# A change to a kernel

A Trainium2 kernel in raw Bass. Each change is traced through the code before it is run; then its result is given, and at the end why.

## The inputs

The reference program's inputs, by name, type and shape:

~~~text
x: float32 [1, 2048, 256]
ctx_1024: float32 [1, 1601, 256]
g_xattn: float32 [1]
g_ffn: float32 [1]
L0_xattn_Wq: float32 [256, 32]
L0_xattn_bq: float32 [32]
L0_xattn_Wk: float32 [256, 32]
L0_xattn_bk: float32 [32]
L0_xattn_Wv: float32 [256, 32]
L0_xattn_bv: float32 [32]
L0_xattn_Wo: float32 [32, 256]
L0_xattn_bo: float32 [256]
L0_ffn_router_w: float32 [256, 8]
L0_ffn_router_b: float32 [8]
L0_ffn_w1: float32 [8, 256, 1024]
L0_ffn_b1: float32 [8, 1024]
L0_ffn_w2: float32 [8, 1024, 256]
L0_ffn_b2: float32 [8, 256]
~~~

## The kernel

This version passes the check below. Parts that the changes do not touch are left out, as marked.

~~~python
from contextlib import ExitStack
import numpy as np
import concourse.bass as bass
from concourse import mybir
F32 = mybir.dt.float32
F32R = mybir.dt.float32r
BF16 = mybir.dt.bfloat16
U16 = mybir.dt.uint16
I32 = mybir.dt.int32
U32 = mybir.dt.uint32
ALU = mybir.AluOpType
ACT = mybir.ActivationFunctionType
AX = mybir.AxisListType
P = 128
S = 2048
D = 256
KEYS = 1601
NH = 8
HD = 4
E = 8
TOPK = 512
FF = 1024
EPS = 1e-5
SCALE = 1.0 / np.sqrt(np.float32(D / NH))
QT = S // P
NC = 4
CT = QT // NC
CW = CT * P
NKT = -(-KEYS // P)
FULLKT = KEYS // P
KREST = KEYS - FULLKT * P
HG = 4
NG = NH // HG
KB = [(0, 512), (512, 512), (1024, 512), (1536, KREST)]
NKB = len(KB) * NG
MAXW = 401
MAXSTEP = 400
QUARTERS = 4
UQ = 2
UW = UQ * P
PARTS = CT // UQ
PER_CHUNK = NG * PARTS
UNITS = NC * PER_CHUNK
TILES = UQ * 2 * QUARTERS
LEAD = 4
PROBS = 6
ROW_V = 28
KROW_M = 24
HALF_BITS = 15
DIGIT = 3
WAYS = 1 << DIGIT
STEPS = HALF_BITS // DIGIT
SPLIT_T = 8
BIG = 4096.0
KD = D // P
NF = FF // P
UP_BANKS = (3, 4, 7)
NT = TOPK // P
PAIRS = NF // 2
LAG = 2
STEPS_F = NF - LAG
DOWN = STEPS_F + NT
C_ID, C_LOW, C_GRP = 0, 128, 256
C_MASK = 384
C_HEAD = 389
C_PT = 391
C_ONE = C_PT + 2 * QT
C_ALL = C_ONE + 128
C_IOTA = C_ALL
C_END = C_IOTA + P
# ... lines 71 to 92 left out
def build(nc, x, ctxt, g_x, g_f, Wq, bq, Wk, bk, Wv, bv, Wo, bo, rw, rb, w1, b1, w2, b2, cf, cdigits, out, x2d):
# ... lines 94 to 101 left out
    with es:
        def sb(name, shape, dt=F32):
            return es.enter_context(nc.sbuf_tensor(name, shape, dt))
        def sem(name):
            return es.enter_context(nc.semaphore(name))
        cst = sb("cst", [P, C_END])
        digits = sb("digits", [P, STEPS, WAYS - 1, E])
        ident = cst[:, C_ID:C_ID + P]
        ident_bf = sb("ident_bf", [P, P], BF16)
# ... lines 111 to 116 left out
        lg = sb("lg", [P, QT, E])
        b1T = sb("b1T", [P, E * NF])
        b2b = sb("b2b", [P, E, D])
        w1raw = sb("w1raw", [P, KD, FF])
        w2raw = sb("w2raw", [P, NF, D])
        w1h = sb("w1h", [P, KD, FF], F32R)
        w1l = sb("w1l", [P, KD, FF], F32R)
        w2h = sb("w2h", [P, NF, D], F32R)
        w2l = sb("w2l", [P, NF, D], F32R)
        arena = ExitStack()
        def ar(name, shape, dt=F32):
            return arena.enter_context(nc.sbuf_tensor(name, shape, dt))
        kpad = ar("kpad", [P, NG, 2, KEYS], BF16)
        vp = ar("vp", [P, NKT, NG, HG, 32])
        qrows = ar("qrows", [P, NG, S], BF16)
# ... lines 132 to 142 left out
        on = ar("on", [P, CT, NG, HG, HD])
# ... lines 144 to 165 left out
        mhalfp = ar("mhalfp", [P, CT])
        b1_sb = ar("b1_sb", [E * NF, P])
        with nc.sbuf_tensor("ctx_sb", [P, NKT, D], F32) as ctx_sb, nc.sbuf_tensor("ctxT", [P, KD, KEYS], F32) as ctxT:
            pass
# ... lines 170 to 174 left out
        toks = sb("toks", [P, NT, D])
        tokh = sb("tokh", [P, KD, TOPK], F32R)
        tokl = sb("tokl", [P, KD, TOPK], F32R)
        hf = sb("hf", [P, 2, TOPK])
        h1h = sb("h1h", [P, NF, TOPK], F32R)
        h1l = sb("h1l", [P, NF, TOPK], F32R)
        onehot = sb("onehot", [P, P, QT], BF16)
        hit = sb("hit", [P, QT, NT], BF16)
# ... lines 183 to 185 left out
        pos_row = sb("pos_row", [P, E * QT], BF16)
        biased = sb("biased", [P, NT, D])
        eo = sb("eo", [P, NT, D])
        rmax = sb("rmax", [P, QT])
        rex = sb("rex", [P, QT, E])
        rsum = sb("rsum", [P, QT])
        score = sb("score", [P, E, QT])
        byt = sb("byt", [P, QT, E])
        bits = sb("bits", [P, 2, QT, E], I32)
        high = sb("high", [P, QT, E], U16)
        rest = sb("rest", [P, 2, QT, E])
        low = sb("low", [P, QT, E], U16)
        ge = sb("ge", [P, WAYS - 1, QT, E], BF16)
        cand = sb("cand", [P, WAYS - 1, E], U16)
        met = sb("met", [P, 2, WAYS, E])
        tops = sb("tops", [P, 2, E])
        gteq = sb("gteq", [P, 2, E * QT], BF16)
        onesw = sb("onesw", [P, 2 * E * QT])
        runs = sb("runs", [P, 2, E, QT])
        offs = sb("offs", [P, 2, E])
        posr = sb("posr", [P, 2, E * QT])
        res = sb("res", [P, E, QT])
        dat = sb("dat", [P, E, QT, 5], BF16)
        gsum = sb("gsum", [P, NT])
        gall = sb("gall", [P, E, NT])
        idx_new = sb("idx_new", [P, NT], U32)
        idx_get = sb("idx_get", [P, NT], U32)
        idx_mid = sb("idx_mid", [P, NT], U32)
        idx_put = sb("idx_put", [P, NT], U32)
        ps = es.enter_context(nc.psum_tensor("ps", [P, 8, 512], F32))
        PV, JOB = 7, 2
        CTX_BANKS = (0, 1, 3, 6)
        job = ps[:, JOB, :]
        s_cst, s_wts, s_gate, s_rwts, s_b1, s_b2 = [sem(n) for n in ("consts_in", "weights_in", "gates_in", "router_in", "b1_in", "b2_in")]
        s_x = [sem(f"x_in{c}") for c in range(NC)]
        s_ctx = [sem(f"ctx_in{c}") for c in range(4)]
        s_zero, s_wrep, s_tg, s_bob, s_bf = [sem(n) for n in ("zeroed", "weights_spread", "tanh_done", "bo_scaled", "consts_cast")]
        s_biasp, s_bias = sem("bias_psum"), sem("bias_ready")
        s_ct, s_ctt, s_ctt1 = sem("ctx_transposed"), sem("ctx_taken_low_half"), sem("ctx_taken_high_half")
        s_kp = sem("k_projected")
        s_v, s_vp = sem("v_transposed"), sem("v_ready")
        s_st1, s_mv1, s_ve1, s_rs1, s_xn = [sem(n) for n in ("ln1_stats", "ln1_mean_var", "ln1_var_eps", "ln1_rstd", "ln1_out")]
        s_st2, s_mv2, s_ve2, s_rs2, s_x2 = [sem(n) for n in ("ln2_stats", "ln2_mean_var", "ln2_var_eps", "ln2_rstd", "ln2_out")]
        s_xb = sem("x_plus_bo")
        s_T, s_Tt, s_Q = sem("xn_transposed"), sem("xn_taken"), sem("q_projected")
        s_xf, s_c1, s_t1, s_c2, s_rows, s_kpad0, s_kpad1 = [sem(n) for n in (
            "qk_biased", "qk_high", "qk_rest", "qk_middle", "qk_rows", "k_padded_group0", "k_padded_group1")]
        s_mm, s_mr, s_nm, s_mhi, s_mp, s_mpl, s_qf = [sem(n) for n in ("max_scores", "max_reduced", "max_negated", "max_high", "max_parts", "max_placed", "q_full")]
        s_sc, s_ex, s_pv, s_o = sem("scores"), sem("probs_ready"), sem("pv_done"), sem("o_taken")
        s_S, s_rec, s_on = sem("o_transposed"), sem("rowsum_inverse"), sem("o_normalised")
        s_N, s_Nt = sem("o_back"), sem("o_back_taken")
        s_W, s_x1, s_X, s_Xt, s_R, s_lg = [sem(n) for n in ("wo_done", "x1_ready", "x2_transposed", "x2T_taken", "router_done", "logits")]
        s_out1, s_x2st = sem("x1_stored"), sem("x2_stored")
        s_b1p, s_b1t = sem("b1_transposed"), sem("b1_ready")
        s_dve = sem("vector_chain")
        s_rd, s_re, s_cmp, s_tot, s_gteq, s_rank = [sem(n) for n in (
            "router_shifted", "router_exp", "compared", "expert_counts", "above_and_equal", "ranks")]
        s_iota = sem("iota_spread")
        s_score, s_dat = sem("router_scores"), sem("score_parts")
        s_gat = [sem(f"rows_gathered{t}") for t in range(NT)]
        s_oh, s_sl, s_slt, s_idx, s_idxt = [sem(n) for n in ("onehots", "slots", "slots_taken", "indices", "indices_taken")]
# ... lines 247 to 255 left out
        def kt_rows(kt):
            return P if kt < FULLKT else KREST
        def at_least(eng, s, n):
            if isinstance(n, int) and n <= 0:
                return
            eng.wait_ge(s, n)
        def apart(eng, s, n):
            at_least(eng, s, n)
            if not isinstance(n, int):
                eng.nop(nofuse=True)
        def unit(u):
            c, r = divmod(u, PER_CHUNK)
            return c, r // PARTS, r % PARTS, r
        def tiles_by(u, i):
            return min(TILES * UNITS, TILES * (u + 1) + TILES * (i + 1 + 2 * LEAD) // (2 * NKT))
        def act_bank(n):
            return n % 3
        def dve_bank(n):
            return 3 + 2 * (n % 2)
        def band(p):
            return slice(64 * p, 64 * p + 64)
        EARLY = tiles_by(0, -1) - TILES
        PLACE = 10
        O_THIS, O_LAST, BACK_AT, WO_AT = (2, 4), (0, 4), (0, 7), (0, 10)
        XN_AT, Q_AT = ((0, 9), (0, 11)), ((1, 3), (1, 6))
        X2_AT, ROUTER_AT = ((2, 6), (2, 8)), (2, 11)
        FIRST_VALUES, FIRST_KEYS, FIRST_QUERIES = (2, 6, 10, 13), (3, 7), 11
        BLOCKS = [("k", j, 0) for j in range(4)] + [("q", 0, 0)] + [("k", j, 1) for j in range(4)] + [("q", 0, 1)]
        def rows_of(c, g):
            return BLOCKS.index(("q", 0, g)) + 1 if c == 0 else NKB + NG * c + g + 1
        def split_rest(eng, op, n, half, w):
            apart(eng, s_rows, n)
            apart(eng, s_c1, n + 1)
            apart(eng, s_xf, n + 1)
            op.tensor_tensor(t1[:, 0:w], xf[:, half, 0:w], c1[:, 0:w], ALU.add).then_inc(s_t1, 1)
        def split_rows(eng, op, n, w, dst):
            apart(eng, s_c2, n + 1)
            op.tensor_tensor(dst, t1[:, 0:w], c2[:, 0:w], ALU.add).then_inc(s_rows, 1)
        @block.sync
        def _(sp):
            sp.sem_inc(s_x2st, 16)
            sp.dma_start(cst[:, :], cf).then_inc(s_cst, 16)
            for t, w in ((wk_sb, Wk), (wq_sb, Wq), (wv_sb, Wv)):
                sp.dma_start(t[:, :, :], w.rearrange("(k p) n -> p k n", p=P)).then_inc(s_wts, 16)
# ... lines 300 to 314 left out
            sp.dma_start(digits[:, :, :], cdigits).then_inc(s_rwts, 16)
            sp.dma_start(b1_sb[:, :], b1.rearrange("e (f p) -> (e f) p", p=P)).then_inc(s_b1, 16)
            sp.dma_start(b2b[:, :, :], b2.rearrange("e h -> (e h)").partition_broadcast(P)).then_inc(s_b2, 16)
            def load_w1(e, half):
                a = FF // 2 * half
                sp.dma_start(w1raw[:, :, a:a + FF // 2], w1_v[:, e, :, a:a + FF // 2]).then_inc(s_w1in[half], 16)
            def load_w2(e, half):
                a = NF // 2 * half
                sp.dma_start(w2raw[:, a:a + NF // 2, :], w2_v[:, e, a:a + NF // 2, :]).then_inc(s_w2in[half], 16)
            for half in range(2):
                load_w1(0, half)
# ... lines 326 to 346 left out
        def _(pool):
# ... lines 348 to 355 left out
            def rstd(c, mv, rs, s_mv, s_ve, s_rs):
                apart(pool, s_mv, c + 1)
                nc.gpsimd.tensor_scalar(rs[:, :], mv[:, :, 1], EPS, None, ALU.add).then_inc(s_ve, 1)
                apart(pool, s_ve, c + 1)
                nc.gpsimd.tensor_tensor(rs[:, :], rs[:, :], mhalfp[:, :], ALU.pow).then_inc(s_rs, 1)
            def add_bo(c):
                apart(pool, s_xn, c + 1)
                nc.gpsimd.tensor_tensor(xs[:, bass.ts(c, CT), :], xs[:, bass.ts(c, CT), :],
                                        bob[:, :].unsqueeze(1).to_broadcast([P, CT, D]), ALU.add).then_inc(s_xb, 1)
            rstd(0, mv1, rstd1, s_mv1, s_ve1, s_rs1)
            for b, (lo, w) in enumerate(KB):
# ... lines 367 to 374 left out
            def ln1_apply(c):
                at_least(pool, s_T, KD * c)
                pool.wait_ge(s_rs1, c + 1)
                for t in range(CT):
                    last = nc.gpsimd.tensor_scalar(xn[:, t, :], xs[:, CT * c + t, :], mv1[:, t, 0:1], rstd1[:, t:t + 1],
                                                   ALU.subtract, ALU.mult)
                last.then_inc(s_xn, 1)
            def ln2_apply(c):
                at_least(pool, s_X, KD * c)
                pool.wait_ge(s_x2st, 16 * (c + 1))
                pool.wait_ge(s_rs2, c + 1)
                for t in range(CT):
                    last = nc.gpsimd.tensor_scalar(x2[:, t, :], xs[:, CT * c + t, :], mv2[:, t, 0:1], rstd2[:, t:t + 1],
                                                   ALU.subtract, ALU.mult)
                last.then_inc(s_x2, 1)
# ... lines 390 to 416 left out
            def gather(e):
                pool.wait_ge(s_idx, e + 1)
                if e > 0:
                    pool.wait_ge(s_tr, KD * e)
                    nc.gpsimd.tensor_copy(idx_get[:, :], idx_new[:, :]).then_inc(s_ig, 1)
                    pool.wait_ge(s_ig, e)
                for t in range(NT):
                    nc.gpsimd.indirect_dma_start(
                        out=toks[:, t, :], out_offset=None, in_=x2d,
                        in_offset=bass.IndirectOffsetOnAxis(ap=idx_get[:, t:t + 1], axis=0)).then_inc(s_gat[t], 16)
            def keep_put(e):
                at_least(pool, s_put, 16 * NT * e)
                apart(pool, s_im, e + 1)
                nc.gpsimd.tensor_copy(idx_put[:, :], idx_mid[:, :]).then_inc(s_ip, 1)
                apart(pool, s_ip, e + 1)
            def keep_mid(e):
                for t in range(NT):
                    pool.wait_ge(s_gat[t], 16 * (e + 1))
                nc.gpsimd.tensor_copy(idx_mid[:, :], idx_get[:, :]).then_inc(s_im, 1)
                apart(pool, s_im, e + 1)
            def scatter(e):
                for t in range(NT):
                    apart(pool, s_eo, NT * e + t + 1)
                    nc.gpsimd.indirect_dma_start(
                        out=out_rows, out_offset=bass.IndirectOffsetOnAxis(ap=idx_put[:, t:t + 1], axis=0),
                        in_=eo[:, t, :], in_offset=None, compute_op=ALU.add).then_inc(s_put, 16)
# ... lines 443 to 463 left out
        def _(act):
            def take(dst, src, s):
                return nc.scalar.activation(dst, src, ACT.Copy).then_inc(s, 1)
            def qk_bias(n, half, kind, g, w, bank, s_ready, cnt_ready):
                col = NG * (kind == "k") + g
                bias = biasqk[:, col:col + 1]
                act.wait_ge(s_ready, cnt_ready)
                at_least(act, s_t1, n)
                if isinstance(n, int) and n < len(BLOCKS):
                    at_least(act, s_v, len([b for b in BLOCKS[:max(n - 1, 0)] if b[0] == "k"]))
                mask = C_MASK + 2 * (kind == "k")
                nc.scalar.activation(c1[:, 0:w], ps[:, bank, 0:w], ACT.Identity, bias=biasneg[:, col:col + 1],
                                     scale=cst[:, mask:mask + 1]).then_inc(s_c1, 1)
                nc.scalar.activation(xf[:, half, 0:w], ps[:, bank, 0:w], ACT.Identity, bias=bias).then_inc(s_xf, 1)
            def take_v(j, g, bank=PV):
                tiles, w = (4, P) if j < 3 else (1, KREST)
                if (j, g) == (0, 0):
                    act.wait_ge(s_zero, 4)
                act.wait_ge(s_v, 4 * g + j + 1)
                for t in range(tiles):
                    last = nc.scalar.activation(vp[0:w, 4 * j + t, g, :, 0:HD],
                                                ps[0:w, bank, P * t:P * t + P].rearrange("p (h r) -> p h r", h=HG)[:, :, ROW_V:], ACT.Copy)
                last.then_inc(s_vp, 1)
            def split_middle(n, kind, w):
                at_least(act, s_rows, n)
                act.wait_ge(s_t1, n + 1)
                mask = C_MASK + 2 * (kind == "k") + 1
                nc.scalar.activation(c2[:, 0:w], t1[:, 0:w], ACT.Copy, scale=cst[:, mask:mask + 1]).then_inc(s_c2, 1)
            act.wait_ge(s_cst, 16)
            nc.scalar.activation(ident_bf[:, :], ident, ACT.Copy).then_inc(s_bf, 1)
            for j in range(4):
                act.wait_ge(s_ct, KD * j + 1)
# ... lines 496 to 513 left out
            def pad_k1(j):
                lo, w = KB[j]
                act.wait_ge(s_rows, 5 + j + 1)
                for b in range(2):
                    last = nc.scalar.activation(kpad[:, 1, b, lo:lo + w], krows[:, j % 2, 0:w], ACT.Copy,
                                                scale=cst[:, C_HEAD + b:C_HEAD + b + 1])
                last.then_inc(s_kpad1, 1)
            taken = [0]
            def next_bank():
                taken[0] += 1
                return act_bank(taken[0] - 1)
# ... lines 525 to 534 left out
            def exp(u, kt, p):
                w = kt_rows(kt)
                step = NKT * u + kt
                act.wait_ge(s_sc, 2 * step + p + 1)
                if p == 0:
                    at_least(act, s_pv, step + 1 - PROBS)
                out_p = probs[0:w, step % PROBS, 2 * p:2 * p + 2, :].rearrange("p h q -> p (h q)")
                nc.scalar.activation(out_p, ps[0:w, next_bank(), :], ACT.Exp, scale=float(SCALE)).then_inc(s_ex, 1)
            def take_o(u):
                c, g, h, r = unit(u)
                act.wait_ge(s_pv, NKT * (u + 1))
                at_least(act, s_S, NG * (c - 1) + g + 1)
                take(osb[:, g, UW * h:UW * h + UW], ps[:, PV, 0:UW], s_o)
            def take_N(c, bank):
                act.wait_ge(s_N, c + 1)
                take(onT[:, :], ps[0:NH * HD, bank, :], s_Nt)
            def take_X(c, k, bank):
                act.wait_ge(s_X, KD * c + k + 1)
                take(x2T[:, k, :], ps[:, bank, :], s_Xt)
            def take_xn(c, k, bank):
                act.wait_ge(s_T, KD * c + k + 1)
                take(xnT[:, k, :], ps[:, bank, :], s_Tt)
# ... lines 557 to 576 left out
            def w1_high(e, pair):
                a = 2 * P * pair
                act.wait_ge(s_w1in[pair // 2], 16 * (e + 1))
                act.wait_ge(s_w1l, PAIRS * (e - 1) + pair + 1)
                take(w1h[:, :, a:a + 2 * P], w1raw[:, :, a:a + 2 * P], s_w1h)
# ... lines 582 to 587 left out
            def rows_high(e):
                for k in range(KD):
                    act.wait_ge(s_tr, KD * e + k + 1)
                    take(tokh[:, k, :], ps[:, 1 + k, :], s_th)
# ... lines 592 to 611 left out
        def _(dve):
            chain = [0]
            def link(ins):
                chain[0] += 1
                ins.then_inc(s_dve, 1)
                dve.wait_ge(s_dve, chain[0])
# ... lines 618 to 644 left out
            def ln_stats(c, src, st, s_st, ts=range(CT)):
                for t in ts:
                    last = nc.vector.bn_stats(st[:, t, :], src(t))
                if t == CT - 1:
                    last.then_inc(s_st, 1)
            def ln_aggr(c, st, mv, s_st, s_mv):
                apart(dve, s_st, c + 1)
                for t in range(CT):
                    last = nc.vector.bn_aggr(mv[:, t, :], st[:, t, :])
                last.then_inc(s_mv, 1)
            def ln_apply(c, src, dst, mv, rs, s_rs, s_done, ts):
                if 0 in ts:
                    dve.wait_ge(s_rs, c + 1)
                for t in ts:
                    last = nc.vector.tensor_scalar(dst[:, t, :], src(t), mv[:, t, 0:1], rs[:, t:t + 1], ALU.subtract, ALU.mult)
                if t == CT - 1:
                    last.then_inc(s_done, 1)
            def xs_tile(c):
                return lambda t: xs[:, bass.ds(CT * c + t, 1), :]
            def ln1_stats(c, ts=range(CT)):
                ln_stats(c, xs_tile(c), stats1, s_st1, ts)
            def ln1_aggr(c):
                ln_aggr(c, stats1, mv1, s_st1, s_mv1)
            def ln1_apply(c, ts=range(CT)):
                if 0 in ts:
                    at_least(dve, s_T, KD * c)
                ln_apply(c, xs_tile(c), xn, mv1, rstd1, s_rs1, s_xn, ts)
            def ln2_stats(c, ts=range(CT)):
                if 0 in ts:
                    apart(dve, s_x1, c + 1)
                ln_stats(c, xs_tile(c), stats2, s_st2, ts)
            def ln2_aggr(c):
                ln_aggr(c, stats2, mv2, s_st2, s_mv2)
            def ln2_apply(c, ts=range(CT)):
                if 0 in ts:
                    dve.wait_ge(s_x2st, 16 * (c + 1))
                ln_apply(c, xs_tile(c), x2, mv2, rstd2, s_rs2, s_x2, ts)
            FIRST2, LAST2 = range(0, CT // 2), range(CT // 2, CT)
            def split(n, half, w, mask, dst):
                split_rest(dve, nc.vector, n, half, w)
                dve.wait_ge(s_t1, n + 1)
                nc.vector.tensor_scalar(c2[:, 0:w], t1[:, 0:w], cst[:, C_MASK + mask + 1:C_MASK + mask + 2], None, ALU.mult).then_inc(s_c2, 1)
                split_rows(dve, nc.vector, n, w, dst)
            dve.wait_ge(s_x[0], 16)
            def take_ctx(j):
                w = KB[j][1]
                dve.wait_ge(s_ct, KD * j + 2)
                nc.vector.tensor_copy(ctxT[:, 1, 512 * j:512 * j + w], ps[:, CTX_BANKS[(KD * j + 1) % 4], 0:w]).then_inc(s_ctt1, 1)
# ... lines 693 to 709 left out
            def next_bank():
                taken[0] += 1
                return dve_bank(taken[0] - 1)
            def max_tile(n):
                u, j = divmod(n, TILES)
                t, a, kq = j // (2 * QUARTERS), j // QUARTERS % 2, j % QUARTERS
                dve.wait_ge(s_mm, n + 1)
                b = next_bank()
                nc.vector.tensor_reduce(mquart[:, t, a, :, kq], ps[:, b:b + 2, 0:MAXW], AX.X, ALU.max).then_inc(s_mr, 1)
                if j == TILES - 1:
                    max_parts(u)
            def max_parts(u):
                dve.wait_ge(s_mr, TILES * (u + 1))
                nc.vector.tensor_reduce(nmax[:, :, :].rearrange("p t (b a) -> p t a b", a=2), mquart[:, :, :, :, :], AX.X, ALU.max,
                                        negate=True).then_inc(s_nm, 1)
                dve.wait_ge(s_nm, u + 1)
                at_least(dve, s_mpl, u)
                nc.vector.tensor_copy(mparts[:, :, :, KROW_M], nmax[:, :, :]).then_inc(s_mhi, 1)
                dve.wait_ge(s_mhi, u + 1)
                nc.vector.tensor_tensor(mparts[:, :, :, KROW_M + 1], nmax[:, :, :], mparts[:, :, :, KROW_M], ALU.subtract).then_inc(s_mp, 1)
            def q_full(u):
                c, g, h, r = unit(u)
                dve.wait_ge(s_mpl, u + 1)
                at_least(dve, s_sc, 2 * NKT * (u + 1 - PER_CHUNK))
                a = CW * c + UW * h
                nc.vector.tensor_tensor(qfull[:, g, UW * h:UW * h + UW], ps[:, next_bank(), 0:UW], qrows[:, g, a:a + UW], ALU.add).then_inc(s_qf, 1)
            def normalise(c, g, bank):
                n = NG * c + g
                sums = ps[:, bank, :].rearrange("p (t h r) -> p t h r", t=CT, h=HG)
                dve.wait_ge(s_S, n + 1)
                nc.vector.reciprocal(rec[:, :, :], sums[:, :, :, HD]).then_inc(s_rec, 1)
                if g == 0:
                    at_least(dve, s_N, c)
                dve.wait_ge(s_rec, n + 1)
                nc.vector.tensor_tensor(on[:, :, g, :, :], sums[:, :, :, 0:HD],
                                        rec[:, :, :].unsqueeze(3).to_broadcast([P, CT, HG, HD]), ALU.mult).then_inc(s_on, 1)
            def residual(c, bank):
                dve.wait_ge(s_W, c + 1)
                dve.wait_ge(s_xb, c + 1)
                rows = xs[:, CT * c:CT * c + CT, :]
                nc.vector.scalar_tensor_tensor(rows, ps[:, bank:bank + 2, :].rearrange("p b (t d) -> p (b t) d", d=D), tg[:, 0:1], rows,
                                               ALU.mult, ALU.add).then_inc(s_x1, 1)
            def w1_low(e, pair):
                a = 2 * P * pair
                dve.wait_ge(s_w1h, PAIRS * e + pair + 1)
                nc.vector.tensor_tensor(w1l[:, :, a:a + 2 * P], w1raw[:, :, a:a + 2 * P],
                                        w1h[:, :, a:a + 2 * P].bitcast(F32), ALU.subtract).then_inc(s_w1l, 1)
            def w2_split(e, pair):
                f, n = 2 * pair, PAIRS * e + pair + 1
                dve.wait_ge(s_w2in[pair // 2], 16 * (e + 1))
                dve.wait_ge(s_dn, DOWN * (e - 1) + (DOWN if pair == PAIRS - 1 else f + 2))
                nc.vector.tensor_copy(w2h[:, f:f + 2, :], w2raw[:, f:f + 2, :]).then_inc(s_w2h, 1)
                dve.wait_ge(s_w2h, n)
                nc.vector.tensor_tensor(w2l[:, f:f + 2, :], w2raw[:, f:f + 2, :],
                                        w2h[:, f:f + 2, :].bitcast(F32), ALU.subtract).then_inc(s_w2l, 1)
            def take_L(c, bank):
                dve.wait_ge(s_R, c + 1)
                nc.vector.tensor_tensor(lg[:, CT * c:CT * c + CT, :], ps[:, bank, 0:CT * E].rearrange("p (t e) -> p t e", e=E),
                                        rbb[:, :].unsqueeze(1).to_broadcast([P, CT, E]), ALU.add).then_inc(s_lg, 1)
            dve.wait_ge(s_zero, 2)
            for n in range(TILES):
# ... lines 771 to 790 left out
                        normalise(c, 0, next_bank())
                    if c > 0 and (r, kt) == O_LAST:
                        normalise(c - 1, 1, next_bank())
                    if c > 0 and (r, kt) == WO_AT:
                        residual(c - 1, next_bank())
                    if c > 0 and r == 1 and kt == 1:
                        ln2_stats(c - 1, FIRST2)
                    if c > 0 and r == 1 and kt == 2:
                        ln2_stats(c - 1, LAST2)
                    if c > 0 and r == 1 and kt == 3:
                        ln2_aggr(c - 1)
                    if c > 0 and (r, kt) == ROUTER_AT:
                        take_L(c - 1, next_bank())
                    if c + 1 < NC and r == 0 and kt == 0:
                        dve.wait_ge(s_x[c + 1], 16)
                        ln1_stats(c + 1, FIRST2)
                    if c + 1 < NC and r == 0 and kt == 1:
                        ln1_stats(c + 1, LAST2)
                    if c + 1 < NC and r == 0 and kt == 2:
                        ln1_aggr(c + 1)
            c = NC - 1
            nc.vector.tensor_copy(low_bf[:, :], cst[:, C_LOW:C_LOW + P])
            nc.vector.tensor_copy(ones_bf[:, :], cst[:, C_ONE:C_ONE + P])
            nc.vector.tensor_copy(iota_b[:, :], cst[:, C_IOTA:C_IOTA + P])
            normalise(c, 1, 3)
            residual(c, 5)
            ln2_stats(c)
            ln2_aggr(c)
            ln2_apply(c)
            dve.wait_ge(s_b1p, 1)
            nc.vector.tensor_copy(b1T[:, :], ps[:, PV, 0:E * NF]).then_inc(s_b1t, 1)
            take_L(c, 2)
            dve.wait_ge(s_lg, NC)
            dve.wait_ge(s_out1, 16 * NC)
            dve.wait_ge(s_x2st, 16 * (NC + 1))
            link(nc.vector.tensor_reduce(rmax[:, :], lg[:, :, :], AX.X, ALU.max))
            nc.vector.tensor_tensor(rex[:, :, :], lg[:, :, :], rmax[:, :].unsqueeze(2).to_broadcast([P, QT, E]),
                                    ALU.subtract).then_inc(s_rd, 1)
            nc.vector.memset(met[:, 0, 0, :], 0.0)
            nc.vector.memset(onesw[:, :], 1.0)
            dve.wait_ge(s_re, 1)
            link(nc.vector.tensor_reduce(rsum[:, :], rex[:, :, :], AX.X, ALU.add))
            link(nc.vector.reciprocal(rsum[:, :], rsum[:, :]))
            link(nc.vector.tensor_tensor(byt[:, :, :], rex[:, :, :], rsum[:, :].unsqueeze(2).to_broadcast([P, QT, E]), ALU.mult))
            byt_bits = byt[:, :, :].bitcast(I32)
            link(nc.vector.tensor_scalar(bits[:, 0, :, :], byt_bits, HALF_BITS, None, ALU.logical_shift_right))
            link(nc.vector.tensor_copy(high[:, :, :], bits[:, 0, :, :]))
            def search_step(n, src, thr_to):
                m = met[:, n % 2, :, :]
                link(nc.vector.tensor_tensor(cand[:, :, :], digits[:, n % STEPS, :, :],
                                             m[:, 0, :].unsqueeze(1).to_broadcast([P, WAYS - 1, E]), ALU.add))
                for a, b in ((0, SPLIT_T), (SPLIT_T, QT)):
                    nc.vector.tensor_tensor(ge[:, :, a:b, :], src[:, a:b, :].unsqueeze(1).to_broadcast([P, WAYS - 1, b - a, E]),
                                            cand[:, :, :].unsqueeze(2).to_broadcast([P, WAYS - 1, b - a, E]), ALU.is_ge).then_inc(s_cmp, 1)
                beside_counts(n)
                dve.wait_ge(s_tot, n + 1)
                link(nc.vector.scalar_tensor_tensor(m[:, 1:, :], ps[:, 1, 0:(WAYS - 1) * E].rearrange("p (w e) -> p w e", e=E), float(TOPK),
                                                    cand[:, :, :], ALU.is_ge, ALU.mult))
                link(nc.vector.tensor_reduce(thr_to, m.rearrange("p w e -> p e w"), AX.X, ALU.max))
            def beside_counts(n):
                if n == 0:
# ... lines 852 to 854 left out
                if n == 2:
                    link(nc.vector.tensor_scalar(rest[:, 0, :, :], bits[:, 1, :, :], 1.0, None, ALU.add))
                if n == STEPS - 1:
                    link(nc.vector.memset(met[:, STEPS % 2, 0, :], 1.0))
                if n == STEPS:
                    nc.vector.tensor_copy(dat[:, :, :, 0:2], cst[:, C_PT:C_PT + 2 * QT].rearrange("p (t j) -> p t j", j=2)
                                          .unsqueeze(1).to_broadcast([P, E, QT, 2]))
                if n == STEPS + 1:
                    link(nc.vector.memset(onesw[:, :].rearrange("p (n t) -> p n t", t=QT)[:, :, 0], 0.0))
            for n in range(STEPS):
                search_step(n, high, met[:, (n + 1) % 2, 0, :] if n < STEPS - 1 else tops[:, 0, :])
            def by_t(a):
                return a.unsqueeze(1).to_broadcast([P, QT, E])
            link(nc.vector.tensor_tensor(rest[:, 1, :, :], high[:, :, :], by_t(tops[:, 0, :]), ALU.subtract))
            link(nc.vector.scalar_tensor_tensor(rest[:, 1, :, :].rearrange("p t e -> p (t e)"), rest[:, 1, :, :].rearrange("p t e -> p (t e)"),
                                                float(1 << 16), rest[:, 0, :, :].rearrange("p t e -> p (t e)"), ALU.mult, ALU.add))
            link(nc.vector.tensor_scalar(low[:, :, :], rest[:, 1, :, :], 0.0, 65535.0, ALU.max, ALU.min))
            for n in range(STEPS, 2 * STEPS):
                search_step(n, low, met[:, (n + 1) % 2, 0, :] if n < 2 * STEPS - 1 else tops[:, 1, :])
            for j, op in enumerate((ALU.is_gt, ALU.is_equal)):
                nc.vector.tensor_tensor(gteq[:, j, :].rearrange("p (e t) -> p t e", t=QT), low[:, :, :], by_t(tops[:, 1, :]), op).then_inc(s_gteq, 1)
# ... lines 876 to 881 left out
            link(nc.vector.tensor_tensor(runs[:, :, :, :].rearrange("p j e t -> p (j e) t"),
                                         runs[:, :, :, :].rearrange("p j e t -> p (j e) t"),
                                         offs[:, :, :].rearrange("p j e -> p (j e)").unsqueeze(2).to_broadcast([P, 2 * E, QT]), ALU.add))
            link(nc.vector.scalar_tensor_tensor(posr[:, :, :].rearrange("p j n -> p (j n)"), runs[:, :, :, :].rearrange("p j e t -> p (j e t)"),
                                                BIG + 1.0, ge_flat, ALU.subtract, ALU.mult))
# ... lines 887 to 891 left out
            def onehots(e, q):
                if q == 0:
                    at_least(dve, s_sl, e)
                a, n = NT * q, QT * e + NT * q
                nc.vector.tensor_tensor(onehot[:, :, a:a + NT], iota_x[:, :, a:a + NT],
                                        pos_row[:, n:n + NT].unsqueeze(1).to_broadcast([P, P, NT]), ALU.is_equal).then_inc(s_oh, 1)
            def hits(e):
                at_least(dve, s_sl, e)
                nc.vector.tensor_tensor(hit[:, :, :], pos_tile[:, QT * e:QT * e + QT].unsqueeze(2).to_broadcast([P, QT, NT]),
                                        iota_b[:, 0:NT].unsqueeze(1).to_broadcast([P, QT, NT]), ALU.is_equal).then_inc(s_hit, 1)
                dve.wait_ge(s_hit, e + 1)
                nc.vector.tensor_tensor(dat_hit[:, :, :, :], dat[:, e, :, :].unsqueeze(2).to_broadcast([P, QT, NT, 5]),
                                        hit[:, :, :].unsqueeze(3).to_broadcast([P, QT, NT, 5]), ALU.mult).then_inc(s_dh, 1)
            ch = chain[0]
            def slots(e):
                dve.wait_ge(s_sl, e + 1)
                got = ps[:, 0, 0:5 * NT].rearrange("p (t j) -> p t j", j=5)
                if e > 1:
                    dve.wait_ge(s_ig, e - 1)
                with nc.allow_low_precision(reason="the sum of two whole numbers below 2048 is exact"):
                    nc.vector.tensor_reduce((idx_get if e == 0 else idx_new)[:, :], got[:, :, 0:2], AX.X, ALU.add).then_inc(s_idx, 1)
                nc.vector.tensor_reduce(gsum[:, :], got[:, :, 2:5], AX.X, ALU.add).then_inc(s_slt, 1)
                dve.wait_ge(s_slt, e + 1)
                nc.vector.tensor_scalar(gall[:, e, :], gsum[:, :], tg[:, 1:2], None, ALU.mult)
            def rows_low(e):
                for k in range(KD):
                    dve.wait_ge(s_th, KD * e + k + 1)
                    nc.vector.tensor_tensor(tokl[:, k, :], ps[:, 1 + k, :], tokh[:, k, :].bitcast(F32), ALU.subtract).then_inc(s_tl, 1)
# ... lines 920 to 951 left out
        def _(pe):
# ... lines 953 to 957 left out
            def k_project(j, g, bank):
                lo, w = KB[j]
                pe.wait_ge(s_ctt, 4 if g else j + 1)
                pe.wait_ge(s_ctt1, 4 if g else j + 1)
                for k in range(KD):
                    last = mm(ps[:, bank, 0:w], wkr[:, k, g, :], ctxT[:, k, lo:lo + w], start=(k == 0), stop=(k == KD - 1))
                last.then_inc(s_kp, 1)
            def transpose_v(j, g, bank=PV):
                n = BLOCKS.index(("k", j, g))
                tiles, w = (4, P) if j < 3 else (1, KREST)
                pe.wait_ge(s_xf, n + 1)
                if g == 0:
                    at_least(pe, s_vp, j)
                for t in range(tiles):
                    last = nc.tensor.transpose(ps[0:w, bank, P * t:P * t + P], xf[:, n % 2, P * t:P * t + w], ident)
                last.then_inc(s_v, 1)
            def transpose_xn(c, k, bank):
                pe.wait_ge(s_xn, c + 1)
                for t in range(CT):
                    last = nc.tensor.transpose(ps[:, bank, P * t:P * t + P], xn[:, t, P * k:P * k + P], ident)
                last.then_inc(s_T, 1)
            def q_project(c, g, bank):
                pe.wait_ge(s_Tt, KD * (c + 1))
                for k in range(KD):
                    last = mm(ps[:, bank, :], wqr[:, k, g, :], xnT[:, k, :], start=(k == 0), stop=(k == KD - 1))
                last.then_inc(s_Q, 1)
# ... lines 984 to 1010 left out
            def next_act(reader):
                n = len(act_readers)
                if n >= 3:
                    pe.wait_ge(*act_readers[n - 3])
                act_readers.append(reader)
                return act_bank(n)
            def next_dve(reader):
                n = len(dve_readers)
                if n >= 2:
                    pe.wait_ge(*dve_readers[n - 2])
                dve_readers.append(reader)
                return dve_bank(n)
# ... lines 1023 to 1038 left out
            def place_max(u):
                pe.wait_ge(s_mp, u + 1)
                bank = next_dve((s_qf, u + 1))
                for t in range(UQ):
                    last = mm(ps[:, bank, P * t:P * t + P], mparts[:, t, :, :].rearrange("p h r -> p (h r)"), ident_bf[:, :], start=True, stop=True)
                last.then_inc(s_mpl, 1)
            def scores(u, kt, p):
                c, g, h, r = unit(u)
                w = kt_rows(kt)
                bank = next_act((s_ex, 2 * (NKT * u + kt) + p + 1))
                for b in range(2):
                    last = mm(ps[0:w, bank, UW * b:UW * b + UW], kpad[band(p), g, b, P * kt:P * kt + w],
                              qfull[band(p), g, UW * h:UW * h + UW], start=True, stop=True)
                last.then_inc(s_sc, 1)
            def pv(u, kt):
                c, g, h, r = unit(u)
                w = kt_rows(kt)
                step = NKT * u + kt
                pe.wait_ge(s_ex, 2 * (step + 1))
                if kt == 0:
                    at_least(pe, s_o, u)
                for hh in range(HG):
                    last = mm(ps[32 * hh:32 * hh + 32, PV, 0:UW], vp[0:w, kt, g, hh, :], probs[0:w, step % PROBS, hh, :],
                              start=(kt == 0), stop=(kt == NKT - 1))
                last.then_inc(s_pv, 1)
            def transpose_o(c, g, bank):
                pe.wait_ge(s_o, PER_CHUNK * c + PARTS * (g + 1))
                for t in range(CT):
                    last = nc.tensor.transpose(ps[:, bank, P * t:P * t + P], osb[:, g, P * t:P * t + P], ident)
                last.then_inc(s_S, 1)
            def transpose_back(c, bank):
                pe.wait_ge(s_on, NG * (c + 1))
                for t in range(CT):
                    last = nc.tensor.transpose(ps[0:NH * HD, bank, P * t:P * t + P],
                                               on[:, t, :, :, :].rearrange("p g h d -> p (g h d)"), ident)
                last.then_inc(s_N, 1)
            def wo(c, bank):
                pe.wait_ge(s_Nt, c + 1)
                for t in range(CT):
                    last = mm(ps[:, bank + t // 2, D * (t % 2):D * (t % 2) + D], onT[:, P * t:P * t + P], wo_sb[:, :], start=True, stop=True)
                last.then_inc(s_W, 1)
            def transpose_x2(c, k, bank):
                pe.wait_ge(s_x2, c + 1)
                for t in range(CT):
                    last = nc.tensor.transpose(ps[:, bank, P * t:P * t + P], x2[:, t, P * k:P * k + P], ident)
                last.then_inc(s_X, 1)
            def router(c, bank):
                pe.wait_ge(s_Xt, KD * (c + 1))
                for t in range(CT):
                    for k in range(KD):
                        last = mm(ps[:, bank, E * t:E * t + E], x2T[:, k, P * t:P * t + P], rw_sb[:, k, :], start=(k == 0), stop=(k == KD - 1))
                last.then_inc(s_R, 1)
            k_project(0, 1, next_act((s_xf, 6)))
# ... lines 1092 to 1111 left out
            for u in range(UNITS):
# ... lines 1113 to 1116 left out
                for kt in range(NKT):
# ... lines 1118 to 1124 left out
                        pv(u, kt - 2)
                    elif u > 0:
                        pv(u - 1, NKT - 2 + kt)
                    if kt == PLACE and u + 1 < UNITS:
                        place_max(u + 1)
                    if (r, kt) == O_THIS:
                        transpose_o(c, 0, next_dve((s_on, NG * c + 1)))
                    if c > 0 and (r, kt) == O_LAST:
                        transpose_o(c - 1, 1, next_dve((s_on, NG * c)))
                    if c > 0 and (r, kt) == BACK_AT:
                        transpose_back(c - 1, next_act((s_Nt, c)))
                    if c > 0 and (r, kt) == WO_AT:
                        wo(c - 1, next_dve((s_x1, c)))
                    if c + 1 < NC and (r, kt) in XN_AT:
                        k = XN_AT.index((r, kt))
                        transpose_xn(c + 1, k, next_act((s_Tt, KD * (c + 1) + k + 1)))
                    if c + 1 < NC and (r, kt) in Q_AT:
                        k = Q_AT.index((r, kt))
                        q_project(c + 1, k, next_act((s_xf, NKB + NG * (c + 1) + k + 1)))
                    if c > 0 and (r, kt) in X2_AT:
                        k = X2_AT.index((r, kt))
                        transpose_x2(c - 1, k, next_act((s_Xt, KD * (c - 1) + k + 1)))
                    if c > 0 and (r, kt) == ROUTER_AT:
                        router(c - 1, next_dve((s_lg, c)))
            c = NC - 1
            for k in range(NKT - 2, NKT):
                pv(UNITS - 1, k)
            pe.wait_ge(s_ex, 2 * NKT * UNITS)
            for sem_n in dve_readers[-2:]:
                pe.wait_ge(*sem_n)
            transpose_o(c, 1, 3)
            pe.wait_ge(s_b1, 16)
            nc.tensor.transpose(ps[:, PV, 0:E * NF], b1_sb[:, :], cst[0:E * NF, C_ID:C_ID + E * NF]).then_inc(s_b1p, 1)
            transpose_back(c, 4)
            wo(c, 5)
            for k in range(KD):
                transpose_x2(c, k, k)
            router(c, 2)
            for n in range(2 * STEPS):
                for t in range(QT):
                    if t % SPLIT_T == 0:
                        pe.wait_ge(s_cmp, 2 * n + t // SPLIT_T + 1)
                    last = mm(ps[:, 1, 0:(WAYS - 1) * E], ones_bf[:, :], ge[:, :, t, :], start=(t == 0), stop=(t == QT - 1))
                last.then_inc(s_tot, 1)
            pe.wait_ge(s_gteq, 2)
            mm(ps[:, 3, 0:2 * P], low_bf[:, :], gteq[:, :, :].rearrange("p j n -> p (j n)"), start=True, stop=False, skip_group_check=True)
            mm(ps[:, 3, P:2 * P], ones_bf[:, :], gteq[:, 0, :], start=False, stop=True, skip_group_check=True).then_inc(s_rank, 1)
            pe.wait_ge(s_dat, 4)
            def fill_slots(e):
                pe.wait_ge(s_dh, e + 1)
                at_least(pe, s_slt, e)
                for t in range(QT):
                    if t % NT == 0:
                        pe.wait_ge(s_oh, QT // NT * e + t // NT + 1)
                    last = mm(ps[:, 0, 0:5 * NT], onehot[:, :, t], dat_hit[:, t, :, :].rearrange("p s j -> p (s j)"),
                              start=(t == 0), stop=(t == QT - 1))
                last.then_inc(s_sl, 1)
            def transpose_rows(e):
                at_least(pe, s_tl, KD * e)
                for t in range(NT):
                    pe.wait_ge(s_gat[t], 16 * (e + 1))
                    for k in range(KD):
                        last = nc.tensor.transpose(ps[:, 1 + k, P * t:P * t + P], toks[:, t, P * k:P * k + P], ident)
                        if t == NT - 1:
                            last.then_inc(s_tr, 1)
            fill_slots(0)
            fill_slots(1)
            transpose_rows(0)
            def up(e, f):
                n = NF * e + f
                pe.wait_ge(s_w1h, PAIRS * e + f // 2 + 1)
                pe.wait_ge(s_w1l, PAIRS * e + f // 2 + 1)
                at_least(pe, s_hf, n - 2)
                terms = [(w, r, k) for k in range(KD) for w, r in ((w1h, tokh), (w1l, tokh), (w1h, tokl))]
                for m, (w, r, k) in enumerate(terms):
                    if f == 0:
                        pe.wait_ge(s_tl if r is tokl else s_th, KD * e + k + 1)
                    last = mm(ps[:, UP_BANKS[f % 3], :], w[:, k, P * f:P * f + P], r[:, k, :], start=(m == 0), stop=(m == len(terms) - 1))
                last.then_inc(s_W1, 1)
            def down(e, f, t):
                out_t = ps[:, 5 + t // 2, D * (t % 2):D * (t % 2) + D]
                for m, (h, w) in enumerate(((h1h, w2h), (h1h, w2l), (h1l, w2h))):
                    last = mm(out_t, h[:, f, P * t:P * t + P], w[:, f, :], start=(f == 0 and m == 0 and t % 2 == 0),
                              stop=(f == NF - 1 and m == 2), skip_group_check=True)
                return last
            def down_ready(e, f):
                pe.wait_ge(s_w2h, PAIRS * e + f // 2 + 1)
                pe.wait_ge(s_w2l, PAIRS * e + f // 2 + 1)
                pe.wait_ge(s_hl, NF * e + f + 1)
            for e in range(E):
                for f in range(NF):
                    up(e, f)
                    if f == NF - 1 and e + 1 < E:
                        transpose_rows(e + 1)
                    if f >= LAG:
                        down_ready(e, f - LAG)
                        if f == LAG:
                            at_least(pe, s_bi, NT * e)
                        for t in range(NT):
                            last = down(e, f - LAG, t)
                        last.then_inc(s_dn, 1)
                    if f == NF - 2 and e + 2 < E:
                        fill_slots(e + 2)
                for f in range(NF - LAG, NF):
                    down_ready(e, f)
                for t in range(NT):
                    for f in range(NF - LAG, NF):
                        last = down(e, f, t)
                    last.then_inc(s_dn, 1)
INS = ["x", "ctx_1024", "g_xattn", "g_ffn", "L0_xattn_Wq", "L0_xattn_bq", "L0_xattn_Wk", "L0_xattn_bk", "L0_xattn_Wv",
       "L0_xattn_bv", "L0_xattn_Wo", "L0_xattn_bo", "L0_ffn_router_w", "L0_ffn_router_b", "L0_ffn_w1", "L0_ffn_b1",
       "L0_ffn_w2", "L0_ffn_b2"]
def kernel(**inputs):
    import concourse.bacc as bacc
    from concourse.bass_utils import run_bass_kernel_spmd
    nc = bacc.Bacc("TRN2", target_bir_lowering=False, num_devices=1)
    arrays = {f"in_{n}": np.ascontiguousarray(inputs[n]) for n in INS}
    arrays["in_consts"], arrays["in_digits"] = constants()
    args = [nc.dram_tensor(n, a.shape, mybir.dt.from_np(a.dtype), kind="ExternalInput").ap() for n, a in arrays.items()]
    out = nc.dram_tensor("out", (1, S, D), F32, kind="ExternalOutput").ap()
    x2d = nc.dram_tensor("x2_rows", (S, D), F32, kind="Internal").ap()
    build(nc, *args, out, x2d)
    r = run_bass_kernel_spmd(nc, [arrays], core_ids=[0])
    return r.results[0]["out"]
~~~

## The check

Each version is built for the chip and then run in the instruction-level simulator with its race detector on. The run must end, and the outputs must be finite and agree with the reference within bounds. A version can fail by a data race, a semaphore race, a deadlock, NaN or inf, wrong values, a read of memory that it has not written, or a refusal by the build. The simulator fills memory that was never written with NaN and refuses most reads of bytes that still belong to an earlier tile.

## Change 1, to the kernel above

~~~diff
--- before.py
+++ after.py
@@ -213,7 +213,7 @@
         idx_mid = sb("idx_mid", [P, NT], U32)
         idx_put = sb("idx_put", [P, NT], U32)
         ps = es.enter_context(nc.psum_tensor("ps", [P, 8, 512], F32))
-        PV, JOB = 7, 2
+        PV, JOB, SPARE = 7, 2, 7
         CTX_BANKS = (0, 1, 3, 6)
         job = ps[:, JOB, :]
         s_cst, s_wts, s_gate, s_rwts, s_b1, s_b2 = [sem(n) for n in ("consts_in", "weights_in", "gates_in", "router_in", "b1_in", "b2_in")]
@@ -818,7 +818,7 @@
             ln2_aggr(c)
             ln2_apply(c)
             dve.wait_ge(s_b1p, 1)
-            nc.vector.tensor_copy(b1T[:, :], ps[:, PV, 0:E * NF]).then_inc(s_b1t, 1)
+            nc.vector.tensor_copy(b1T[:, :], ps[:, 4, 0:E * NF]).then_inc(s_b1t, 1)
             take_L(c, 2)
             dve.wait_ge(s_lg, NC)
             dve.wait_ge(s_out1, 16 * NC)
@@ -1152,23 +1152,32 @@
             pe.wait_ge(s_ex, 2 * NKT * UNITS)
             for sem_n in dve_readers[-2:]:
                 pe.wait_ge(*sem_n)
+            def keep_busy(n):
+                for _ in range(n):
+                    mm(ps[:, SPARE, :].rearrange("p (r c) -> p r c", c=P), ident_bf[:, :], ident_bf[:, :].unsqueeze(1).to_broadcast([P, 4, P]), start=True, stop=True)
             transpose_o(c, 1, 3)
+            transpose_back(c, 4)
+            keep_busy(3)
+            wo(c, 5)
             pe.wait_ge(s_b1, 16)
-            nc.tensor.transpose(ps[:, PV, 0:E * NF], b1_sb[:, :], cst[0:E * NF, C_ID:C_ID + E * NF]).then_inc(s_b1p, 1)
-            transpose_back(c, 4)
-            wo(c, 5)
+            nc.tensor.transpose(ps[:, 4, 0:E * NF], b1_sb[:, :], cst[0:E * NF, C_ID:C_ID + E * NF]).then_inc(s_b1p, 1)
+            keep_busy(24)
             for k in range(KD):
                 transpose_x2(c, k, k)
+            keep_busy(3)
             router(c, 2)
+            keep_busy(13)
             for n in range(2 * STEPS):
                 for t in range(QT):
                     if t % SPLIT_T == 0:
                         pe.wait_ge(s_cmp, 2 * n + t // SPLIT_T + 1)
                     last = mm(ps[:, 1, 0:(WAYS - 1) * E], ones_bf[:, :], ge[:, :, t, :], start=(t == 0), stop=(t == QT - 1))
                 last.then_inc(s_tot, 1)
+                keep_busy(9 if n == STEPS - 1 else 5)
             pe.wait_ge(s_gteq, 2)
             mm(ps[:, 3, 0:2 * P], low_bf[:, :], gteq[:, :, :].rearrange("p j n -> p (j n)"), start=True, stop=False, skip_group_check=True)
             mm(ps[:, 3, P:2 * P], ones_bf[:, :], gteq[:, 0, :], start=False, stop=True, skip_group_check=True).then_inc(s_rank, 1)
+            keep_busy(15)
             pe.wait_ge(s_dat, 4)
             def fill_slots(e):
                 pe.wait_ge(s_dh, e + 1)
@@ -1187,8 +1196,12 @@
                         last = nc.tensor.transpose(ps[:, 1 + k, P * t:P * t + P], toks[:, t, P * k:P * k + P], ident)
                         if t == NT - 1:
                             last.then_inc(s_tr, 1)
+                    if e == 0:
+                        keep_busy(3)
             fill_slots(0)
+            keep_busy(6)
             fill_slots(1)
+            keep_busy(4)
             transpose_rows(0)
             def up(e, f):
                 n = NF * e + f
~~~

### Trace

1. The hunks, in order.
 - The name `SPARE = 7` is added beside `PV, JOB = 7, 2`. It is the same physical PSUM bank as `PV`.
 - The VectorE copy into `b1T` now reads `ps[:, 4, 0:E * NF]` instead of bank 7.
 - The PE tail gets `keep_busy(n)`: n bf16 matmuls into all of bank 7, with `ident_bf` as both operands and no semaphore. `transpose_back(c, 4)` and `wo(c, 5)` move ahead of the b1 transpose, which now writes bank 4. Calls of 3, 24, 3 and 13 matmuls are added, then 5 or 9 in each search step, then 15.
 - `transpose_rows` calls `keep_busy(3)` after each t when `e == 0`. Calls of 6 and 4 follow the first two `fill_slots`.

2. Operand legality of `keep_busy`. The output is `ps[:, SPARE, :]` viewed as [128, 4, 128] fp32, which is 512 values or 2048 bytes, exactly one bank. The Trainium skill (PSUM) limits a matmul output to one bank, so this fits. The stationary operand is [128, 128] bf16. The moving operand is `unsqueeze(1).to_broadcast([P, 4, P])`, with 4 x 128 = 512 columns and a step of 0 in the middle dimension. Partitions come from dim 0 on both sides. Could a three-dimensional moving operand be refused? The count kernel already passes `ge[:, :, t, :]`, [128, 7, 8], through the same `mm`, and here output and moving shapes agree. The body of `mm` is left out, but `place_max` gives it bf16 operands with `ident_bf[:, :]` moving. No input is written by a matmul, so a repeated source element is only a broadcast read.

3. Who writes `ident_bf` before the first read? ScalarE: `nc.scalar.activation(ident_bf[:, :], ident, ACT.Copy).then_inc(s_bf, 1)`. PE already reads it in `place_max(u)`, and `place_max(15)` is issued at u = 14, kt = 10, long before the tail. The explicit `s_bf` wait is in left-out lines, but every new read follows those reads on one queue. The tensor is allocated with `sb` before `arena`, so no later tensor takes its bytes.

4. Can the first `keep_busy` meet the last reader of the PV bank? The last reader is `take(osb[...], ps[:, PV, 0:UW], s_o)` for u = 15. PARTS = 4/2 = 2, PER_CHUNK = 2*2 = 4 and UNITS = 4*4 = 16. `transpose_o(3, 1, 3)` waits `s_o >= 4*3 + 2*2 = 16`. Each of the 16 `take_o` calls raises `s_o` by one, on an engine instruction, so 16 means that all reads are complete. The three dummy matmuls come after `transpose_o` and `transpose_back` on the queue. That closes the ScalarE read. The last `pv` group ended with `stop=(kt == NKT - 1)` at kt = 12, so no accumulation is open in bank 7.

5. Can they meet the b1 read, which used to be in bank 7? The copy now reads bank 4 and the transpose writes bank 4, with the same 64 columns on both sides (E*NF = 8*8). Producer and consumer agree, joined by `s_b1p`.

6. Is bank 4 free at the b1 transpose? `transpose_back(3, 4)` writes `ps[0:32, 4, 0:512]`, and ScalarE reads it by `take(onT[:, :], ps[0:NH * HD, bank, :], s_Nt)`. The PE order is `transpose_back`, `keep_busy(3)`, `wo`, b1 transpose. `wo(3, 5)` begins with `pe.wait_ge(s_Nt, c + 1)`, which is 4. All four reads of `onT`'s source are complete before PE goes on. The earlier VectorE pair reads of banks 3-4 are closed by the two `dve_readers[-2:]` waits. `wo` itself writes banks 5 + t//2 = 5 and 6, so it does not touch bank 4. In the old order the b1 data would have been at risk in this bank; the moved lines remove that.

7. Who next writes bank 4? `up(0, 1)` with `UP_BANKS[1] = 4`. Is the VectorE read of b1 complete by then? VectorE issues the copy, then `take_L`, the search and much later `rows_low(0)`, which raises `s_tl`. `up(0, 0)` waits `s_tl >= 1` and `>= 2` on its `tokl` terms. The Trainium skill (PSUM) says VectorE's queue is strict FIFO, so those later increments follow the copy's finish; besides, PE must pass `s_cmp >= 1`, raised behind `link` waits. Within this tail the printed PE lines put `keep_busy`, `x2` transposes (banks 0, 1), router (2), counts (1), ranks (3), slots (0) and rows (1, 2), so bank 4 stays intact until `up(0, 1)`.

8. Does the later b1 transpose form a cycle? PE now needs `s_Nt = 4` before raising `s_b1p`. That needs `s_N`, then `s_on = 8` from `normalise(3, 1, 3)`. VectorE issues `normalise`, `residual`, the ln2 steps and only then `dve.wait_ge(s_b1p, 1)`. `residual(3, 5)` needs `s_W = 4`, raised by `wo`, which waits for nothing from the copy. A ScalarE wait on `s_b1t` ahead of `take_N` would already have hung before, because VectorE reached the copy only after `s_W`. PE's `transpose_x2` waits `s_x2`, raised before the copy. No cycle.

9. `b1_sb` is an arena tensor and is now read later. Can a tail tensor overwrite it first? Every VectorE write after the copy is behind `s_b1p`. The copies to `low_bf`, `ones_bf` and `iota_b` come earlier, but they were unordered against the b1 transpose in the old order: no wait between them and it ran through VectorE's tail. A writer on another engine gated by a `s_N` or `s_W` count of 4 would be newly exposed; one gated by `s_X` stays covered. The full layout and some ScalarE and GpSimd tail lines are left out, so this remains a small doubt without evidence of a fault. The matching DMA wait, `pe.wait_ge(s_b1, 16)`, moved with its transpose.

10. Counts in the search loop. For n = 0 PE sums 16 matmuls into bank 1, raises `s_tot` to 1, then runs 5 dummies. At n = 4 there are 9, and at n = 9 there are 5. `keep_busy` assigns no `last`, and every call comes after `last.then_inc`, so increments stay on the real producers. The VectorE read of bank 1 may overlap the dummies, but those write bank 7. The Trainium skill (PSUM) puts collisions and the `first_mm` clearing at bank x quadrant, so sums in bank 1 and ranks in bank 3 are unaffected. The rank group has its `stop=True` before `keep_busy(15)`.

11. `transpose_rows(0)`: for t = 0 two transposes go to banks 1 and 2, then three dummies. At t = 3 `s_tr` rises by 2, then three dummies. ScalarE's `rows_high` reads banks 1 and 2, not 7. For `e > 0` no dummy runs.

12. Hand-over of bank 7 to the feed-forward. The last dummy precedes `up(0, 0)`. `up(0, 2)` writes bank 7 with `start=(m == 0)`, which overwrites the identity values, and matmuls complete in program order. No dummy follows, so the readers of the `up` result never see one.

13. Weighing. The riskiest new access is the first `keep_busy` write to bank 7, which is also `PV`; `pe.wait_ge(s_o, 16)` in `transpose_o(3, 1, 3)` closes it. The bank 4 reuse is closed by `wo`'s `s_Nt` wait. No new increment or wait count exists, and the only remaining doubt is step 9's unseen overlay. The forecast is a pass.

Verdict before the run: it passes the check (chance of passing: 90 in 100).

### Result

The version passed the check. It also gave the right result on a Trainium2 chip.

## Why change 1 passed

A near version failed with a data race:

~~~text
RaceCondition: Single-core race (core 0)
WRITE(toks) without proper synchronization with prior op READ(kpad) which is PE instruction #2753, but this WRITE is only synchronized with PE instructions through #2747. The current op is SDMA packets on SWDGE queue 0 (qPoolDynamic) engines 0,1,2,3,4,5,6,7,8,9,10,11,12,13,14,15 (#0 on engine 0).
Prior Instruction I-7946 :  PE Matmult out=[dt.float32@ps_set+3584:[[4096, 128], [1, 512]]] in=[dt.bfloat16@kpad_set:[[6404, 128], [1, 512]], dt.bfloat16@ident_bf_set:[[128, 128], [1, 128]]] start_tensor_calc=True stop_tensor_calc=True tile_size=(128, 128) tile_position=(0, 0) 
[cut]
~~~

From that version to this one:

~~~diff
--- before.py
+++ after.py
@@ -1155,5 +1155,5 @@
             def keep_busy(n):
                 for _ in range(n):
-                    mm(ps[:, SPARE, :], ident_bf[:, :], kpad[:, 0, 0, 0:512], start=True, stop=True)
+                    mm(ps[:, SPARE, :].rearrange("p (r c) -> p r c", c=P), ident_bf[:, :], ident_bf[:, :].unsqueeze(1).to_broadcast([P, 4, P]), start=True, stop=True)
             transpose_o(c, 1, 3)
             transpose_back(c, 4)
~~~

The easiest place to break is what `keep_busy` reads, more than bank 7, which it writes. The passing version uses `ident_bf` for both operands. `ident_bf` is made with `sb` before `arena` opens, so by the code's layout no later tensor takes its bytes.

The near version passed `kpad[:, 0, 0, 0:512]` instead. `kpad` is an `ar` tensor, while `toks` is made with `sb` further down; the message shows their bytes overlap. The first gather into `toks` waits on `s_idx`, `slots(0)` raises that after `s_sl >= 1`, and `fill_slots(0)` puts the `s_sl` increment on its last matmul. The six matmuls of `keep_busy(6)` follow that increment and raise nothing, so the gather does not wait for them. The message fits: ordered through #2747, racing read #2753, exactly six later. That these are those six is likely, since the message names no call.

The deciding rule comes from the code and the message: a compute instruction's read issued after its engine's last increment that a writer on another engine or queue waits for, directly or through other engines, is not ordered before that writer. With `ident_bf` the same dummies remain unordered against the gather, but share no bytes with it.

Bank 7 is kept right by `pe.wait_ge(s_o, ...)`, which is 16 in `transpose_o(3, 1, 3)`, and bank 4 by `pe.wait_ge(s_Nt, c + 1)` in `wo`.

The trace in hindsight. Step 3 decided it: "allocated with `sb` before `arena`, so no later tensor takes its bytes" is the property the near version lacks. Step 13 ranked the bank 7 write as the riskiest access, and no step followed the dummies past `s_sl` to the gather. Steps 4 and 6 close banks 7 and 4 with the right counts, 16 and 4. Step 9 rested on left-out layout and tail lines; the simulator pass settles its `b1_sb` overlay doubt for the checker, and the chip run adds only one right result. Step 2 leaned on the left-out body of `mm`; the build accepted the operands.

To carry over. When filler matmuls are added after a producer's last semaphore increment, check that their operands, and not only their output bank, lie in bytes that no later tensor reuses, since a writer waiting on that increment is not ordered behind them.
